# A change to a kernel

A Trainium2 kernel in raw Bass. Each change is traced through the code before it is run; then its result is given, and at the end why.

## The inputs

From the reference program:

~~~python
kernel_name = 'mk_xattn_ffn_d4_seqx_r8_9ecff3'
~~~

The reference program's inputs, by name, type and shape:

~~~text
x: float32 [16, 64, 128]
ctx_1024: float32 [16, 64, 128]
fside_1x16xSxS2_0: float32 [1, 16, 64, 64]
mask_BxS2_if0: int32 [16, 64]
mask_Bx1xSxS2_ik1: int32 [16, 1, 64, 64]
L0_xattn_Wq: float32 [128, 128]
L0_xattn_bq: float32 [128]
L0_xattn_Wk: float32 [128, 128]
L0_xattn_bk: float32 [128]
L0_xattn_Wv: float32 [128, 128]
L0_xattn_bv: float32 [128]
L0_xattn_Wo: float32 [128, 128]
L0_xattn_bo: float32 [128]
L0_ffn_gate_w: float32 [128, 8]
L0_ffn_gate_b: float32 [8]
L0_ffn_rw1: float32 [8, 128, 256]
L0_ffn_rb1: float32 [8, 256]
L0_ffn_rw2: float32 [8, 128, 256]
L0_ffn_rb2: float32 [8, 256]
L0_ffn_rw3: float32 [8, 256, 128]
L0_ffn_rb3: float32 [8, 128]
L0_ffn_sw1: float32 [2, 128, 256]
L0_ffn_sb1: float32 [2, 256]
L0_ffn_sw2: float32 [2, 128, 256]
L0_ffn_sb2: float32 [2, 256]
L0_ffn_sw3: float32 [2, 256, 128]
L0_ffn_sb3: float32 [2, 128]
L1_xattn_wqg: float32 [128]
L1_xattn_bqg: float32 [128]
L1_xattn_wkg: float32 [128]
L1_xattn_bkg: float32 [128]
L1_xattn_wvg: float32 [128]
L1_xattn_bvg: float32 [128]
L1_xattn_wql: float32 [128]
L1_xattn_bql: float32 [128]
L1_xattn_wkl: float32 [128]
L1_xattn_bkl: float32 [128]
L1_xattn_wvl: float32 [128]
L1_xattn_bvl: float32 [128]
L1_xattn_wp: float32 [128]
L1_xattn_bp: float32 [128]
L1_ffn_weight_q: int8 [128, 128]
L1_ffn_weight_scale: float32 [128]
L1_ffn_bias: float32 [128]
L2_xattn_Wk: float32 [128, 128]
L2_xattn_bk: float32 [128]
L2_xattn_Wv: float32 [128, 128]
L2_xattn_bv: float32 [128]
L2_xattn_Wq: float32 [128, 128]
L2_xattn_bq: float32 [128]
L2_xattn_Woff: float32 [80, 128]
L2_xattn_boff: float32 [80]
L2_xattn_Wo: float32 [128, 128]
L2_xattn_bo: float32 [128]
L2_ffn_scores: float32 [512, 8]
L2_ffn_expert_weights: float32 [512, 2]
L2_ffn_expert_indices: int32 [512, 2]
L2_ffn_w1: float32 [8, 128, 512]
L2_ffn_w2: float32 [8, 512, 128]
L2_ffn_bias: float32 [128]
L3_xattn_W_q: float32 [128, 128]
L3_xattn_b_q: float32 [128]
L3_xattn_W_k: float32 [128, 128]
L3_xattn_b_k: float32 [128]
L3_xattn_W_v: float32 [128, 128]
L3_xattn_b_v: float32 [128]
L3_xattn_W_o: float32 [128, 128]
L3_xattn_b_o: float32 [128]
L3_ffn_w_gate: float32 [384, 128]
L3_ffn_w_up: float32 [384, 128]
L3_ffn_w_down: float32 [128, 384]
~~~

## The kernel

This version passes the check below. Parts that the changes do not touch are left out, as marked.

~~~python
from contextlib import ExitStack
import numpy as np
import concourse.bass as bass
from concourse import mybir
P = 128
B, S, D = 16, 64, 128
T = B * S
NT = T // P
H, HD = 16, 8
NK = 5
NE, NSH, TOPK, FH = 8, 2, 2, 256
T2 = 512
# ... lines 13 to 21 left out
ROWS = ["L0_xattn_bv", "L0_xattn_bo", "L1_xattn_wqg", "L1_xattn_wql", "L1_xattn_bqg", "L1_xattn_bql",
# ... lines 23 to 28 left out
MATS = ["L0_xattn_Wq", "L0_xattn_Wk", "L0_xattn_Wv", "L0_xattn_Wo",
# ... lines 30 to 32 left out
C_ID = 0
# ... lines 34 to 36 left out
C_IOTA = C_REF + S
C_ONES = C_IOTA + NE
C_END = C_ONES + 64
def shape_constants():
# ... lines 41 to 48 left out
    ones = c[:, C_ONES:C_ONES + 64].reshape(P, 2, 4, HD)
    for par in range(2):
        for h2 in range(2):
# ... lines 52 to 63 left out
def over(ap, axis, n):
    wide = ap.unsqueeze(axis)
    shape = list(wide.shape)
    shape[axis] = n
    return wide.broadcast_to(shape)
def build(nc, A, out):
    ctx = ExitStack()
    with ctx:
        def sb(name, shape, dt=F32):
            return ctx.enter_context(nc.sbuf_tensor(name, shape, dt))
        def sem(name):
            return ctx.enter_context(nc.semaphore(name))
        V, G, PE, AC = nc.vector, nc.gpsimd, nc.tensor, nc.scalar
        const = sb("const", [P, C_END])
        rows = sb("rows", [P, len(ROWS), D])
        cols = sb("cols", [P, NC_EXP + 4 * NQ + 2])
        mats = sb("mats", [P, len(MATS), D])
        woff = sb("woff", [P, 2, S])
# ... lines 82 to 85 left out
        ctx_tm = sb("ctx_tm", [P, NT, D])
        stats = sb("stats", [P, NT, 6])
        mv = sb("mv", [P, NT, 2])
# ... lines 89 to 94 stand in the diff
        def row(name):
            return rows[:, ROWS.index(name), :]
        def col(name):
            i = COLS.index(name)
            return cols[:, i:i + 1]
        def mat(name):
            return mats[:, MATS.index(name), :]
        ident = const[:, C_ID:C_ID + P]
        dve_chain, pool_chain = sem("dve_chain"), sem("pool_chain")
        chained = {"dve": 0, "pool": 0}
        def dve_link(ins):
            chained["dve"] += 1
            ins.then_inc(dve_chain, 1)
            V.wait_ge(dve_chain, chained["dve"])
        def dve_mark(ins):
            chained["dve"] += 1
            ins.then_inc(dve_chain, 1)
            return chained["dve"]
        def pool_link(ins):
# ... lines 114 to 122 stand in the diff
        b3 = sb("b3", [NQ, D])
        gate_w = sb("gate_w", [P, NE])
        gate_b = sb("gate_b", [P, NE])
# ... lines 126 to 128 left out
        block = ctx.enter_context(nc.Block())
        first_mats = 4
        mats0_in = sem("mats0_in")
        @block.sync
        def _(sp):
            x_rows = A["x"].rearrange("(j p) d -> p j d", p=P)
            for k in range(2):
                sp.dma_start(x_tm[:, 4 * k:4 * k + 4], x_rows[:, 4 * k:4 * k + 4]).then_inc(x_in[k], 16)
            sp.dma_start(const[:], A["const"]).then_inc(const_in, 16)
            sp.dma_start(cols[:], A["cols"]).then_inc(cols_in, 16)
            sp.dma_start(rows[:, 0:2], A["rows"][0:2].partition_broadcast(P)).then_inc(rows0_in, 16)
            sp.wait_ge(ctxf_in, 16)
            sp.wait_ge(const_in, 16)
            sp.dma_start(w1, A["moe0_w1"]).then_inc(moe0_in, 16)
            sp.dma_start(w2, A["moe0_w2"]).then_inc(moe0_in, 16)
            sp.dma_start(w3, A["moe0_w3"]).then_inc(moe0_in, 16)
# ... lines 145 to 165 stand in the diff
        shift = sb("shift", [P, NT])
        ON_DVE = 5
        def tile_stats(j):
            return V.bn_stats(stats[:, j, :], x_tm[:, j, :])
        def layernorm(feature_major=True, between=None):
# ... lines 171 to 174 left out
            def _(dve):
                if n == 0:
                    for j in range(NT):
                        if j % 4 == 0:
                            dve.wait_ge(x_in[j // 4], 16)
# ... lines 180 to 214 left out
            if feature_major:
                @block.tensor
                def _(pe):
                    if n == 0:
                        pe.wait_ge(const_in, 16)
                    for k in range(2):
# ... lines 221 to 224 left out
                        for j in range(4):
                            ins = PE.transpose(ps[:, 4 + k, 128 * j:128 * j + 128], h_tm[:, 4 * k + j, :], ident)
# ... lines 227 to 237 left out
        k_fm = sb("k_fm", [P, T])
        q_fm = sb("q_fm", [P, T])
# ... lines 240 to 246 stand in the diff
        masks = arena[:, 9216:9728].bitcast(I32).rearrange("p (j k) -> p j k", j=NT)
        seen = arena[:, 9728:10240].rearrange("p (j k) -> p j k", j=NT)
        seen_scale = arena[:, 7168:7680].rearrange("p (j k) -> p j k", j=NT)
        seen_bias = l2buf[:].rearrange("p (j h k) -> p j h k", j=NT, h=H)
        def keys_values(n, layer, wk, wv, bq, bk, bv, masked, work, banks, ready, keys=None):
            s = lambda name: sem(f"{layer}_{name}")
            k_ps, k_sb = keys or (s("k_ps"), s("k_sb"))
            kx_ready = s("kx")
            v_ps, v_sb, vx_ready, bq_ok = s("v_ps"), s("v_sb"), s("vx"), s("bq")
            vdup = work[:, 0:2048].rearrange("p (i b e) -> p i b e", i=4, b=4)
# ... lines 257 to 268 left out
            def expand_keys(dve):
                dve.wait_ge(k_sb, 2)
                for k in range(2):
                    src = over(k_fm[:, 512 * k:512 * k + 512].rearrange("p (b k) -> p b k", b=8), 2, 4)
                    hm = over(over(const[:, C_HM:C_HM + 4], 2, S), 1, 8)
# ... lines 274 to 280 stand in the diff
            def guard_values(dve, half):
                dve.wait_ge(v_sb, 4)
                guard(vdup[:, 2 * half:2 * half + 2].rearrange("p i b e -> p (i b e)"), 1024, work[:, 2048:5120])
                if half == 1:
                    V.sem_inc(v_sb, 1)
# ... lines 286 to 303 stand in the diff
                if layer == "L0":
# ... lines 305 to 311 stand in the diff
                if not keys:
                    pe.wait_ge(k_sb, 2)
                for g in range(4):
                    if g >= nb:
                        pe.wait_ge(v_sb, g - nb + 1)
                    for b in range(4):
                        for h2 in range(2):
                            ins = PE.matmul(ps[64 * h2:64 * h2 + 64, banks[g % nb], 128 * b:128 * b + 128],
                                            ctx_fm[:, (4 * g + b) * S:(4 * g + b + 1) * S], mat(wv),
# ... lines 321 to 323 left out
            def _(act):
                ready(act)
                act.wait_ge(cols_in, 16)
# ... lines 327 to 331 left out
            def _(dve):
                ready(dve)
                dve.wait_ge(const_in, 16)
                dve.wait_ge(cols_in, 16)
                V.tensor_scalar(bqs[:, int(masked):int(masked) + 1], col(bq), 1.0 if masked else SCALE, None,
                                ALU.mult).then_inc(bq_ok, 1)
            return (kx_ready, vx_ready, bq_ok, guard), (evacuate, guard_keys, expand_keys, guard_values, spread_values, v_sb)
        def attention(n, layer, wq, wo, bo, prepared, masked, bm_ready=None):
            if masked:
                kx_ready, vx_ready, bq_ok, guard = prepared
            else:
                kx_ready, vx_ready, bq_ok, v_sb = prepared
            s = lambda name: sem(f"{layer}_{name}")
            bo_added = s("bo_added")
# ... lines 346 to 358 stand in the diff
                def _(pe):
                    pe.wait_ge(x_done, n)
                    for k in range(2):
                        wait_h_fm(pe, k)
                        PE.matmul(ps[:, 6 + k, :], mat(wq), h_fm[:, 512 * k:512 * k + 512],
# ... lines 364 to 377 left out
            else:
                @block.gpsimd
                def _(pool):
                    wait_h_tm(pool)
                    pool.wait_ge(rows0_in, 16)
                    pool.wait_ge(v_sb, 4)
                    G.tensor_tensor(x_tm[:], x_tm[:], over(row(bo), 1, NT), ALU.add).then_inc(bo_added, 1)
            @block.tensor
            def _(pe):
                pe.wait_ge(q_ok if masked else q_sb, 1)
                pe.wait_ge(kx_ready, 1)
                def scores(t):
                    if t == NT // 2:
                        pe.wait_ge(q_ok if masked else q_sb, 2)
                    if t == NT // 2 and not masked:
                        pe.wait_ge(kx_ready, 2)
                    if t == 1 and not masked:
                        pe.wait_ge(v_sb, 2)
# ... lines 396 to 406 left out
                def transposes(j):
                    pe.wait_ge(clean if masked else exp_ready, j + 1)
                    if j == 0 and not masked:
                        pe.wait_ge(v_sb, 4)
                    for k in range(2):
                        if j >= 1:
                            pe.wait_ge(pt_ready, 2 * (j - 1) + k + 1)
                        for c in range(4):
                            ins = PE.transpose(ps[:, 4 + k, 128 * c:128 * c + 128],
                                               prob[j % 3][:, (4 * k + c) * 128:(4 * k + c + 1) * 128], ident)
                        ins.then_inc(ptT_ready, 1)
# ... lines 418 to 438 stand in the diff
                        transposes(t - 1)
                    if 0 <= t - 2 < NT:
                        weigh_values(t - 2)
# ... lines 442 to 456 stand in the diff
                    if 0 <= t - 1 < NT:
                        j = t - 1
                        if j >= 2:
                            act.wait_ge(o_ready, j - 1)
                        for k in range(2):
# ... lines 462 to 472 stand in the diff
                        pr3 = prob[j % 3].rearrange("p (h k) -> p h k", h=H)
                        G.tensor_tensor(pr3, pr3, over(mx[:, j % 2], 2, S), ALU.subtract).then_inc(sub_ready, 1)
            @block.vector
            def _(dve):
                if masked:
                    dve.wait_ge(bm_ready, NT)
                for t in range(NT + 5):
                    if t < NT:
# ... lines 481 to 486 left out
                        if masked:
# ... lines 488 to 496 left out
                        else:
# ... lines 498 to 503 left out
                            for g in range(2):
                                dve.wait_ge(dve_chain, marks[g])
                                V.tensor_tensor(pr[:, g::2], sc[g], over(mx4[:, g::2], 3, S), ALU.subtract)\
# ... lines 507 to 509 left out
                    if 0 <= t - 1 < NT and masked:
                        j = t - 1
                        dve.wait_ge(exp_ready, j + 1)
                        V.tensor_scalar(prob[j % 3], prob[j % 3], 0.0, None, ALU.max).then_inc(clean, 1)
                    if 0 <= t - 3 < NT:
# ... lines 515 to 526 stand in the diff
                            dve.wait_ge(bo_added, 1)
                        dve.wait_ge(y_ready, j + 1)
                        V.tensor_tensor(x_tm[:, j], x_tm[:, j], ps[:, 7, 0:128], ALU.add).then_inc(y_added, 1)
                    if 0 <= t - 5 < NT:
                        dve.wait_ge(y_added, t - 4)
# ... lines 532 to 534 left out
        def first_keys_values():
            s = lambda name: sem(f"L0_{name}")
            k_ps, k_sb, kx_ready = s("k_ps"), s("k_sb"), s("kx")
            v_ps, v_sb, vx_ready, bq_ok = s("v_ps"), s("v_sb"), s("vx"), s("bq")
            vdup = arena[:, 7168:9216].rearrange("p (i b e) -> p i b e", i=4, b=4)
            v_banks = (2, 3, 4, 5)
            @block.tensor
            def _(pe):
                pe.wait_ge(mats0_in, 16)
                pe.wait_ge(ctxf_in, 16)
# ... lines 545 to 547 left out
            def keep_keys(act):
                act.wait_ge(cols_in, 16)
# ... lines 550 to 555 left out
            def _(pe):
                def values(g):
# ... lines 558 to 563 left out
                values(0)
                values(1)
                pe.wait_ge(k_sb, 2)
                for k in range(2):
                    wait_h_fm(pe, k)
                    PE.matmul(ps[:, 6 + k, :], mat("L0_xattn_Wq"), h_fm[:, 512 * k:512 * k + 512],
                              start=True, stop=True).then_inc(l0_q_ps, 1)
                values(2)
                values(3)
            @block.scalar
            def _(act):
                act.wait_ge(bq_ok, 1)
                for k in range(2):
                    act.wait_ge(l0_q_ps, k + 1)
                    AC.activation(q_fm[:, 512 * k:512 * k + 512], ps[:, 6 + k, :], ACT.Identity,
# ... lines 579 to 594 stand in the diff
                dve.wait_ge(cols_in, 16)
                V.tensor_scalar(bqs[:, 0:1], col("L0_xattn_bq"), SCALE, None, ALU.mult).then_inc(bq_ok, 1)
                for k in range(2):
                    dve.wait_ge(k_sb, k + 1)
                    src = k_fm[:, 512 * k:512 * k + 512].rearrange("p (b k) -> p b k", b=8)
                    for h in range(4):
                        ins = V.tensor_scalar(kx[:, 8 * k:8 * k + 8, h], src, const[:, C_HM + h:C_HM + h + 1], None, ALU.mult)
                    ins.then_inc(kx_ready, 1)
                dve.wait_ge(rows0_in, 16)
                for g in range(4):
                    dve.wait_ge(v_ps, g + 1)
                    V.tensor_tensor(vdup[:, g], ps[:, v_banks[g], :].rearrange("p (b e) -> p b e", b=4),
                                    over(row("L0_xattn_bv"), 1, 4), ALU.add).then_inc(v_sb, 1)
            return kx_ready, vx_ready, bq_ok, v_sb
        l0_q_ps, l0_q_sb = sem("L0_q_ps"), sem("L0_q_sb")
        l0 = first_keys_values()
        attention(0, "L0", "L0_xattn_Wq", "L0_xattn_Wo", "L0_xattn_bo", l0, False)
        def moe0(n):
            s = lambda name: sem(f"moe0_{name}")
# ... lines 614 to 616 left out
            up_ps, silu_ok, glu_ok, y_ps, y_added = s("up_ps"), s("silu"), s("glu"), s("y_ps"), s("y_added")
# ... lines 618 to 659 left out
            def _(pe):
# ... lines 661 to 675 left out
                def down(u):
                    e, half = units[u]
                    pe.wait_ge(glu_ok, 2 * u + 2)
                    if u >= 2:
                        pe.wait_ge(y_added, u - 1)
# ... lines 681 to 709 left out
            def _(act):
                for u, (e, half) in enumerate(units):
# ... lines 712 to 719 left out
                    if u == SHARED + 1:
                        for k in range(2):
                            act.wait_ge(gT_ps, k + 1)
                            AC.activation(gT[:, 512 * k:512 * k + 512], ps[0:NQ, 6 + k, :], ACT.Copy).then_inc(gT_ok, 1)
            @block.vector
            def _(dve):
# ... lines 726 to 728 left out
                def accumulate(u):
# ... lines 730 to 733 left out
                    if u >= 2:
                        dve.wait_ge(y_added, u - 1)
# ... lines 736 to 740 left out
                    ins.then_inc(y_added, 1)
                for u, (e, half) in enumerate(units):
# ... lines 743 to 755 left out
                    if u == SHARED + 1:
                        dve.wait_ge(y_added, SHARED - 1)
# ... lines 758 to 766 left out
                dve.wait_ge(y_added, len(units) - 1)
                all_stats(range(4))
                accumulate(len(units) - 1)
                dve.wait_ge(y_added, len(units))
                all_stats(range(4, NT))
                V.sem_inc(x_done, 1)
# ... lines 773 to 793 stand in the diff
        @block.gpsimd
        def _(pool):
            pool.wait_ge(scales_ok, 1)
            pool_link(G.tensor_tensor(blocks, blocks, over(winv[:], 2, 32), ALU.mult))
            pool_link(G.tensor_scalar(blocks, blocks, MAGIC, -MAGIC, ALU.add, ALU.add))
            G.tensor_tensor(blocks, blocks, over(wsc[:], 2, 32), ALU.mult).then_inc(wq_ok, 1)
# ... lines 800 to 828 stand in the diff
                pool.wait_ge(kg_ok, 2 * i + 1)
                G.tensor_tensor(ka[:, i], ka[:, i], over(row(f"L1_xattn_bk{name}"), 1, NT), ALU.add)\
                    .then_inc(kg_ok, 1)
        @block.scalar
        def _(act):
            act.wait_ge(cols_in, 16)
            act.wait_ge(ctxf_in, 16)
# ... lines 836 to 840 left out
        def keys_values_l2(pe, banks):
            wkv = mats[:, MATS.index("L2_xattn_Wk"):MATS.index("L2_xattn_Wk") + 2, :].rearrange("p a b -> p (a b)")
            bkv = over(rows[0:1, ROWS.index("L2_xattn_bk"):ROWS.index("L2_xattn_bk") + 2, :]
# ... lines 844 to 855 left out
        def keys_values_l2_blocks(act, banks):
            act.wait_ge(cleared, KV_CLEAR)
            for bank in banks:
                act.wait_ge(kv_ps, bank + 1)
                for b in range(2):
                    r = slice(S * b, S * b + S)
                    for v in range(2):
                        src = ps[r, 6 + bank % 2, :].rearrange("p (j v h d) -> p j v h d", j=2, v=2, h=H)[:, :, v]
                        ins = AC.activation(kv[r, 2 * bank:2 * bank + 2, :, v, b, :], src, ACT.Copy)
                    ins.then_inc(kv_ok, 1)
        def channel_attention(n):
            s = lambda name: sem(f"chan_{name}")
# ... lines 868 to 885 left out
            def _(pe):
                pe.wait_ge(wq_ok, 1)
                pe.wait_ge(x_done, n)
                for k, (bank, c0, c1) in enumerate(weight_banks):
                    if k == 2:
                        pe.wait_ge(wT_ok, 1)
                    for c in range(c0, c1):
                        ins = PE.transpose(ps[:, bank, P * (c - c0):P * (c - c0) + P], wn[:, c, :], ident)
                    ins.then_inc(wT_ps, 1)
# ... lines 895 to 904 left out
                pe.wait_ge(wT_ok, 3)
# ... lines 906 to 918 left out
            def _(dve):
                for i in range(sets):
# ... lines 921 to 931 left out
                    dve.wait_ge(cleared, AB_CLEAR)
# ... lines 933 to 947 left out
            def _(act):
                for k, (bank, c0, c1) in enumerate(weight_banks):
                    act.wait_ge(wT_ps, k + 1)
                    AC.activation(wT[:, c0:c1, :].rearrange("p c k -> p (c k)"), ps[:, bank, 0:P * (c1 - c0)], ACT.Copy)\
                        .then_inc(wT_ok, 1)
                for i in range(sets):
                    act.wait_ge(sub_ok, i + 1)
                    AC.activation(at[:, B * i:B * i + B], at[:, B * i:B * i + B], ACT.Exp,
# ... lines 956 to 962 stand in the diff
        l3_keys = (sem("L3_k_ps"), sem("L3_k_sb"))
        def int8_linear(n):
            s = lambda name: sem(f"int8_{name}")
# ... lines 966 to 970 left out
            y = arena[:, 2048:3072].rearrange("p (j c) -> p j c", j=NT)
            xq = arena[:, 3072:3584].bitcast(BF16).rearrange("p (j c) -> p j c", j=NT)
# ... lines 973 to 983 stand in the diff
                dve_link(V.tensor_reduce(am, h_tm[:], AX.X, ALU.max, apply_absolute_value=True))
                dve_link(V.tensor_scalar(xs, am, 1e-6, 1.0 / 127.0, ALU.max, ALU.mult))
                dve_link(V.reciprocal(inv, xs))
# ... lines 987 to 990 left out
                for k in range(2):
                    r = slice(4 * k, 4 * k + 4)
# ... lines 993 to 1018 left out
            def _(act):
                keys_values_l2_blocks(act, (2, 3))
                act.wait_ge(xT_ps, 1)
                AC.activation(xT, ps[:, 0, :].bitcast(BF16), ACT.Copy).then_inc(xT_ok, 1)
        int8_linear(3)
        def deformable(n):
            s = lambda name: sem(f"def_{name}")
# ... lines 1026 to 1046 left out
            parts = [v.bitcast(BF16).rearrange("p (i c) -> p i c", i=3) for v in (l2buf[:, 3840:4608], v4[:, 3136:3904])]
# ... lines 1048 to 1083 left out
            def keep_positions(act, k):
                hg, c = MOVES[k]
                act.wait_ge(mv_ps, k + 1)
                AC.activation(ixm[:, hg, c], ps[:, 3, c], ACT.Copy).then_inc(ix_ok, 1)
# ... lines 1088 to 1102 left out
            def positions(eng, E, link, g, pairs, done):
# ... lines 1104 to 1108 left out
                eng.wait_ge(scales_ok, 2)
# ... lines 1110 to 1124 left out
                E.tensor_tensor(parts[g][:, 2, c], t, parts[g][:, 1, c], ALU.subtract).then_inc(done, 1)
# ... lines 1126 to 1130 left out
            def _(dve):
                positions(dve, V, dve_link, 0, slice(0, 4), parts_ok)
                dve.wait_ge(qt_ps, 1)
                for c in range(4):
                    src = ps[:, c // 2, 256 * (c % 2):256 * (c % 2) + 256].rearrange("p (b h d) -> p h b d", b=2, h=H)
# ... lines 1136 to 1216 left out
            def _(act):
                def spread_q(hg):
# ... lines 1219 to 1221 left out
                    src = over(qt[:, :, 4 * hg:4 * hg + 4].rearrange("p i h b d -> p i (h b d)"), 2, NK)
                    dst = qx[:, hg % 2].rearrange("p (i k h) c -> p i k (h c)", i=4, k=NK)
                    AC.activation(dst, src, ACT.Copy, scale=qscale).then_inc(qx_ok, 1)
                def absolute(u, c):
# ... lines 1226 to 1229 left out
                    AC.activation(hats[:, u % 2, 2 * c:2 * c + 2, :].rearrange("p r c -> p (r c)"), ps[:, m % 3, :],
                                  ACT.Abs, bias=const[:, C_NEGM:C_NEGM + 1]).then_inc(abs_ok, 1)
# ... lines 1232 to 1240 left out
                def keep_values(w):
# ... lines 1242 to 1245 left out
                    src = ps[:, 6:8, 0:320].rearrange("p k (r c) -> p k r c", c=32)[:, :, :, 16:32]
                    dst = sv[:, hg % 2, 20 * jp:20 * jp + 20].rearrange("p (k r) c -> p k r c", k=2)
                    AC.activation(dst, src, ACT.Copy).then_inc(v_ok, 1)
# ... lines 1249 to 1267 left out
                for b in range(2):
                    src = cxn[:].rearrange("p i g (h b d) -> p i (g h) b d", h=4, b=2)[:, :, :, b, :]
                    ins = AC.activation(cx[:, :, b, :].rearrange("p i (h d) -> p i h d", h=H), src, ACT.Copy)
                ins.then_inc(cx_ok, 1)
                for k in range(2):
                    act.wait_ge(cT_ps, k + 1)
                    dst = o_fm[:, 512 * k:512 * k + 512].rearrange("p (i t b q) -> p i t b q", i=2, t=2, b=2)
                    src = ps[:, k, :].rearrange("p (i b t q) -> p i t b q", i=2, b=2, t=2)
# ... lines 1276 to 1279 left out
            def _(dve):
# ... lines 1281 to 1290 left out
                def multiply(w):
# ... lines 1292 to 1295 left out
                    src = ps[:, 6:8, 0:320].rearrange("p k (r c) -> p k r c", c=32)[:, :, :, 0:16]
# ... lines 1297 to 1312 left out
                def context(hg):
# ... lines 1314 to 1320 left out
                    values = sv[:, hg % 2].rearrange("p r (b d) -> p (r b) d", b=2)
# ... lines 1322 to 1351 left out
        def _(pe):
            pe.wait_ge(picks_ok, 1)
        deformable(4)
        moe2_in = sem("moe2_in")
        bias_in, bm_ready, bm_done = sem("bias_in"), sem("bias_seen"), sem("bias_ready")
# ... lines 1357 to 1360 left out
        def moe2(n, beside_experts, beside_gelu):
            s = lambda name: sem(f"moe2_{name}")
            up_ps, g_ok, y_ps, y_added, gates_ok = s("up_ps"), s("gelu"), s("y"), s("y_added"), s("gates")
# ... lines 1364 to 1369 left out
            def _(dve):
# ... lines 1371 to 1385 left out
                for e in range(NE):
                    dve.wait_ge(y_ps, e + 1)
                    if e >= 1:
                        dve.wait_ge(y_added, e)
# ... lines 1390 to 1393 left out
                    ins.then_inc(y_added, 1)
                    beside_experts(dve, e)
                dve.wait_ge(y_added, NE)
# ... lines 1397 to 1401 left out
            def _(pe):
# ... lines 1403 to 1412 left out
                def down(e):
                    pe.wait_ge(g_ok, 4 * e + 4)
                    if e >= 2:
                        pe.wait_ge(y_added, e - 1)
# ... lines 1417 to 1436 left out
        def _(sp):
            sp.wait_ge(x_done, 2)
            sp.dma_start(m2w1, A["moe2_w1"]).then_inc(moe2_in, 16)
            sp.dma_start(m2w2, A["moe2_w2"]).then_inc(moe2_in, 16)
            sp.dma_start(idx[:], A["moe2_idx"]).then_inc(moe2_in, 16)
            sp.dma_start(gw[:], A["moe2_gw"]).then_inc(moe2_in, 16)
# ... lines 1443 to 1449 stand in the diff
            sp.dma_start(masks, A["attn_mask"].rearrange("(j p) k -> p j k", p=P)).then_inc(bias_in, 16)
            for b in range(2):
                sp.dma_start(bias[S * b:S * b + S].rearrange("p (h k) -> p h k", h=H),
                             A["attn_bias"].rearrange("h q k -> q h k")).then_inc(bias_in, 16)
        def free_after_5(eng):
            eng.wait_ge(x_done, 5)
        l3, (evacuate, guard_keys, expand_keys, guard_values, spread_values, l3_v_sb) = keys_values(
            6, "L3", "L3_xattn_W_k", "L3_xattn_W_v", "L3_xattn_b_q", "L3_xattn_b_k", "L3_xattn_b_v",
            True, l2buf[:, 0:5120], (6, 7, 3, 2), free_after_5, keys=l3_keys)
        seen_order = (7, 6, 5, 4, 3, 2, 1, 0)
        def beside_experts(dve, e):
# ... lines 1461 to 1469 left out
            if e == 3:
# ... lines 1471 to 1476 left out
                V.tensor_scalar(pen, seen, 1e4, -1e4, ALU.mult, ALU.add)
                V.tensor_scalar(seen_scale, seen, SCALE, None, ALU.mult)
                dve_link(V.tensor_tensor(bias, bias, tmp, ALU.add))
            if e in (4, 5, 6):
                if e == 6:
                    dve.wait_ge(l3[1], 4)
                for j in seen_order[3 * (e - 4):3 * (e - 3)]:
                    V.tensor_tensor(seen_bias[:, j], bias.rearrange("p (h k) -> p h k", h=H),
                                    over(seen[:, j], 1, H), ALU.mult).then_inc(bm_ready, 1)
        @block.gpsimd
        def _(pool):
            pen = arena[:, 7680:8192].rearrange("p (j k) -> p j k", j=NT)
            for i, j in enumerate(seen_order):
                pool.wait_ge(bm_ready, i + 1)
                G.tensor_tensor(seen_bias[:, j], seen_bias[:, j], over(pen[:, j], 1, H), ALU.add)\
# ... lines 1492 to 1498 stand in the diff
        def ffn3(n):
            s = lambda name: sem(f"ffn3_{name}")
# ... lines 1501 to 1529 left out
            def _(pe):
                def maximum(m):
                    pe.wait_ge(col_ok, m + 1)
                    PE.matmul(ps[:, 7, 0:P], amax.broadcast_to([P, P]), ident, start=True, stop=True).then_inc(all_ps, 1)
                maximum(X)
                pe.wait_ge(wT_ok, 3)
# ... lines 1536 to 1657 left out
        out_done = sem("out_done")
        @block.sync
        def _(sp):
            for k in range(2):
                sp.wait_ge(halves_done, k + 1)
                sp.dma_start(out.rearrange("(j p) d -> p j d", p=P)[:, 4 * k:4 * k + 4], x_tm[:, 4 * k:4 * k + 4])\
                    .then_inc(out_done, 16)
            sp.wait_ge(out_done, 32)
def kernel(**inputs):
# ... lines 1667 to 1677 left out
    woff = np.zeros((P, 2, S), np.float32)
# ... lines 1679 to 1708 left out
    arrays, A = {}, {}
    for name, v in send.items():
        v = np.ascontiguousarray(v)
        arrays[f"in_{name}"] = v
        A[name] = nc.dram_tensor(f"in_{name}", v.shape, mybir.dt.from_np(v.dtype), kind="ExternalInput").ap()
# ... lines 1714 to 1717 left out
~~~

## The check

Each version is built for the chip and then run in the instruction-level simulator with its race detector on. The run must end, and the outputs must be finite and agree with the reference within bounds. A version can fail by a data race, a semaphore race, a deadlock, NaN or inf, wrong values, a read of memory that it has not written, or a refusal by the build. The simulator fills memory that was never written with NaN and refuses most reads of bytes that still belong to an earlier tile.

## Change 1, to the kernel above

~~~diff
--- before.py
+++ after.py
@@ -89,6 +89,7 @@
         rstd = sb("rstd", [P, NT])
         kexp = sb("kexp", [P, B * 4 * S])
         v4 = sb("v4", [P, B * 8 * 32])
+        VC = 2 * HD + 2
         arena = sb("arena", [P, 10240])
         weights = sb("weights", [P, 8192])
         ps = ctx.enter_context(nc.psum_tensor("ps", [P, 8, 512], F32))
@@ -114,9 +115,9 @@
             chained["pool"] += 1
             ins.then_inc(pool_chain, 1)
             G.wait_ge(pool_chain, chained["pool"])
-        x_in, const_in, ctxf_in, ctxt_in = [sem("x_in0"), sem("x_in1")], sem("const_in"), sem("ctxf_in"), sem("ctxt_in")
-        rows_in, cols_in, mats_in = sem("rows_in"), sem("cols_in"), sem("mats_in")
-        rows0_in = sem("rows0_in")
+        x_in, const_in, ctxf_in, rest_in = [sem("x_in0"), sem("x_in1")], sem("const_in"), sem("ctxf_in"), sem("rest_in")
+        cols_in, rows0_in = sem("cols_in"), sem("rows0_in")
+        REST = 16 * 11
         moe0_in = sem("moe0_in")
         x_done = sem("x_done")
         hf_ready = sem("hf_ready")
@@ -145,21 +146,29 @@
             sp.dma_start(b3[:], A["moe0_b3"]).then_inc(moe0_in, 16)
             sp.dma_start(gate_w[:], A["gate_w"]).then_inc(moe0_in, 16)
             sp.dma_start(gate_b[:], A["gate_b"].partition_broadcast(P)).then_inc(moe0_in, 16)
-            sp.dma_start(rows[:, 2:], A["rows"][2:].partition_broadcast(P)).then_inc(rows_in, 16)
-            sp.dma_start(ctx_tm[:], A["ctx"].rearrange("(j p) d -> p j d", p=P)).then_inc(ctxt_in, 16)
-            sp.dma_start(mats[:, first_mats:], A["mats"][:, first_mats:]).then_inc(mats_in, 16)
-            sp.dma_start(woff[:], A["woff"]).then_inc(mats_in, 16)
+            sp.dma_start(rows[:, 2:], A["rows"][2:].partition_broadcast(P)).then_inc(rest_in, 16)
+            sp.dma_start(ctx_tm[:], A["ctx"].rearrange("(j p) d -> p j d", p=P)).then_inc(rest_in, 16)
+            sp.dma_start(mats[:, first_mats:], A["mats"][:, first_mats:]).then_inc(rest_in, 16)
+            sp.dma_start(woff[:], A["woff"]).then_inc(rest_in, 16)
         @block.scalar
         def _(act):
             act.dma_start(mats[:, 0:first_mats], A["mats"][:, 0:first_mats]).then_inc(mats0_in, 16)
             act.dma_start(ctx_fm[:], A["ctx_fm"]).then_inc(ctxf_in, 16)
         cleared = sem("cleared")
-        V4_CLEAR, KV_CLEAR, AB_CLEAR, V4_CLEAR_AGAIN = 1, 2, 3, 4
+        V4_CLEAR, KV_CLEAR, AB_CLEAR, V4_CLEAR_AGAIN = 3, 4, 5, 8
+        def clear_values(pool, cleared_so_far):
+            values = v4[:, 0:B * 8 * VC].rearrange("p (b m) -> p b m", m=VC)
+            G.memset(values, 0.0).then_inc(cleared, 1)
+            pool.wait_ge(cleared, cleared_so_far + 1)
+            for h2 in range(2):
+                r = slice(S * h2, S * h2 + S)
+                G.memset(values[r, :, 2 * HD + h2:2 * HD + h2 + 1], 1.0).then_inc(cleared, 1)
+            pool.wait_ge(cleared, cleared_so_far + 3)
         table, table_set = sb("table", [P, 2]), sem("table_set")
         @block.gpsimd
         def _(pool):
             G.memset(table[:], 1.0).then_inc(table_set, 1)
-            G.memset(v4[:], 0.0).then_inc(cleared, 1)
+            clear_values(pool, 0)
         n_sub, n_fm = [0], [0]
         stat_ready, std_ready, tr_ready = sem("var"), sem("std"), sem("hT")
         shift_ready, h_first, h_rest = sem("shift"), sem("h_first"), sem("h_rest")
@@ -240,7 +249,7 @@
         o_fm = sb("o_fm", [P, T])
         SCALE = 1.0 / float(np.sqrt(np.float32(HD)))
         kx = kexp[:].rearrange("p (b h k) -> p b h k", b=B, h=4)
-        vx = v4[:].rearrange("p (b c m) -> p b c m", b=B, c=8)
+        vx = v4[:, 0:B * 8 * VC].rearrange("p (b c m) -> p b c m", b=B, c=8)
         l2buf = sb("l2buf", [P, 8192])
         bqs = sb("bqs", [P, 2])
         bias = arena[:, 8192:9216]
@@ -274,7 +283,7 @@
                     ins = V.tensor_tensor(kx[:, 8 * k:8 * k + 8], src, hm, ALU.mult)
                 ins.then_inc(kx_ready, 1)
             def evacuate(dve, g):
-                dve.wait_ge(rows_in, 16)
+                dve.wait_ge(rest_in, REST)
                 dve.wait_ge(v_ps, g + 1)
                 V.tensor_tensor(vdup[:, g], ps[:, banks[g % nb], :].rearrange("p (b e) -> p b e", b=4),
                                 over(row(bv), 1, 4), ALU.add).then_inc(v_sb, 1)
@@ -286,18 +295,13 @@
             def guard_keys(dve):
                 dve.wait_ge(k_sb, 2)
                 guard(k_fm[:], T, work[:, 2048:5120])
-            def spread_values(act, parts=range(4)):
-                act.wait_ge(v_sb, 5 if masked else 4)
-                act.wait_ge(cleared, V4_CLEAR_AGAIN if masked else V4_CLEAR)
-                for part in parts:
-                    h2, par = part // 2, part % 2
+            def spread_values(act, parts=range(2)):
+                act.wait_ge(v_sb, 5)
+                act.wait_ge(cleared, V4_CLEAR_AGAIN)
+                for h2 in parts:
                     r = slice(64 * h2, 64 * h2 + 64)
-                    c0 = (par * 2 + h2) * HD
-                    for g in range(4):
-                        src = vdup[r, g].rearrange("p b (c h d) -> p b c h d", c=4, h=4)[:, :, :, par * 2 + h2, :]
-                        dst = vx[r, 4 * g:4 * g + 4].rearrange("p b (c t) m -> p b c t m", t=2)[:, :, :, par, c0:c0 + HD]
-                        ins = AC.activation(dst, src, ACT.Copy)
-                    ins.then_inc(vx_ready, 1)
+                    src = vdup[r].rearrange("p i b (c h d) -> p (i b) c h d", c=8, h=2)[:, :, :, h2, :]
+                    AC.activation(vx[r, :, :, HD * h2:HD * h2 + HD], src, ACT.Copy).then_inc(vx_ready, 1)
             @block.tensor
             def _(pe):
                 ready(pe)
@@ -305,7 +309,7 @@
                     pe.wait_ge(ctxf_in, 16)
                     pe.wait_ge(mats0_in, 16)
                 else:
-                    pe.wait_ge(mats_in, 32)
+                    pe.wait_ge(rest_in, REST)
                 for k in range(0 if keys else 2):
                     PE.matmul(ps[:, 6 + k, :], mat(wk), ctx_fm[:, 512 * k:512 * k + 512],
                               start=True, stop=True).then_inc(k_ps, 1)
@@ -346,13 +350,14 @@
             prob = [arena[:, 1024 * i:1024 * i + 1024] for i in range(3)]
             pT = [arena[:, 3072 + 1024 * i:4096 + 1024 * i] for i in range(2)]
             mx = arena[:, 6144:6144 + 32].rearrange("p (i h) -> p i h", i=2)
-            rb = arena[:, 6208:6208 + 128]
-            ones = const[:, C_ONES:C_ONES + 64].rearrange("p (t m) -> p t m", t=2)
+            rb = arena[:, 6208:6208 + 32].rearrange("p (i c h) -> p i c h", i=2, c=8)
+            o_tm = arena[:, 6336:6592].rearrange("p (i f) -> p i f", i=2)
+            o_at = ps[:, 6, 0:8 * VC].rearrange("p (c m) -> p c m", c=8)
             q_ps, q_sb = (s("q_ps"), s("q_sb")) if masked else (l0_q_ps, l0_q_sb)
             q_ok, mx_ready, clean = (s("q_ok"), s("max"), s("clean")) if masked else (None, None, None)
             sc_ready, sc_read, sub_ready, exp_ready = s("scores"), s("scores_read"), s("less_max"), s("exp")
             ptT_ready, pt_ready = s("probsT"), s("probsT_sb")
-            o_ready, rb_ready = s("o_ps"), s("sums")
+            o_ready, rb_ready, ot_ready, oT_ready = s("o_ps"), s("sums"), s("o_tm"), s("o_T")
             of_ready, y_ready, y_added = s("o_fm"), s("y"), s("y_added")
             if masked:
                 @block.tensor
@@ -418,21 +423,26 @@
                 def weigh_values(j):
                     pe.wait_ge(pt_ready, 2 * j + 2)
                     if j == 0:
-                        pe.wait_ge(vx_ready, 4)
+                        pe.wait_ge(vx_ready, 2)
                     else:
-                        pe.wait_ge(of_ready, j)
+                        pe.wait_ge(ot_ready, j)
                     for b in range(2):
                         for c in range(8):
-                            g = c // 2
-                            PE.matmul(ps[32 * g:32 * g + 32, 6, 64 * b:64 * b + 64], vx[:, 2 * j + b, c, :],
-                                      pT[j % 2][:, 128 * c + 64 * b:128 * c + 64 * b + 64],
-                                      start=(c % 2 == 0), stop=(c % 2 == 1))
-                    for c in range(8):
-                        ins = PE.matmul(ps[32 * (c // 2):32 * (c // 2) + 32, 6, 128:256], ones[:, c % 2, :],
-                                        pT[j % 2][:, 128 * c:128 * c + 128], start=(c % 2 == 0), stop=(c % 2 == 1))
+                            ins = PE.matmul(o_at[64 * b:64 * b + 64, c, :], pT[j % 2][:, 128 * c + 64 * b:128 * c + 64 * b + 64],
+                                            vx[:, 2 * j + b, c, :], start=True, stop=True)
                     ins.then_inc(o_ready, 1)
+                def turn_output(j):
+                    pe.wait_ge(ot_ready, j + 1)
+                    if j >= 1:
+                        pe.wait_ge(y_added, j)
+                    PE.transpose(ps[:, 7, 128:256], o_tm[:, j % 2, :], ident).then_inc(oT_ready, 1)
                 scores(0)
-                for t in range(NT + 3):
+                for t in range(NT + 4):
+                    if 0 <= t - 4 < NT:
+                        j = t - 4
+                        pe.wait_ge(of_ready, j + 1)
+                        PE.matmul(ps[:, 7, 0:128], o_fm[:, j * P:j * P + P], mat(wo), start=True, stop=True)\
+                            .then_inc(y_ready, 1)
                     if t + 1 < NT:
                         scores(t + 1)
                     if 0 <= t - 1 < NT and not masked:
@@ -442,15 +452,10 @@
                     if 0 <= t - 1 < NT and masked:
                         transposes(t - 1)
                     if 0 <= t - 3 < NT:
-                        j = t - 3
-                        pe.wait_ge(of_ready, j + 1)
-                        if j >= 1:
-                            pe.wait_ge(y_added, j)
-                        PE.matmul(ps[:, 7, 0:128], o_fm[:, j * P:j * P + P], mat(wo), start=True, stop=True)\
-                            .then_inc(y_ready, 1)
+                        turn_output(t - 3)
             @block.scalar
             def _(act):
-                for t in range(NT + 2):
+                for t in range(NT + 4):
                     if t < NT:
                         act.wait_ge(sub_ready, t + 1)
                         AC.activation(prob[t % 3], prob[t % 3], ACT.Exp).then_inc(exp_ready, 1)
@@ -462,11 +467,15 @@
                             act.wait_ge(ptT_ready, 2 * j + k + 1)
                             AC.activation(pT[j % 2][:, 512 * k:512 * k + 512], ps[:, 4 + k, :], ACT.Copy)\
                                 .then_inc(pt_ready, 1)
+                    if 0 <= t - 3 < NT:
+                        j = t - 3
+                        act.wait_ge(oT_ready, j + 1)
+                        AC.activation(o_fm[:, j * P:j * P + P], ps[:, 7, 128:256], ACT.Copy).then_inc(of_ready, 1)
             if masked:
                 @block.gpsimd
                 def _(pool):
                     wait_h_tm(pool)
-                    pool.wait_ge(rows_in, 16)
+                    pool.wait_ge(rest_in, REST)
                     pool_link(G.tensor_tensor(x_tm[:], x_tm[:], over(row(bo), 1, NT), ALU.add))
                     for j in range(NT):
                         pool.wait_ge(mx_ready, j + 1)
@@ -515,12 +524,14 @@
                         j = t - 3
                         dve.wait_ge(o_ready, j + 1)
                         if masked:
-                            dve_link(V.tensor_scalar(rb, ps[:, 6, 128:256], 1.0, None, ALU.max))
-                            V.reciprocal(rb, rb).then_inc(rb_ready, 1)
+                            dve_link(V.tensor_scalar(rb[:, j % 2], o_at[:, :, 2 * HD:VC], 1.0, None, ALU.max))
+                            V.reciprocal(rb[:, j % 2], rb[:, j % 2]).then_inc(rb_ready, 1)
                         else:
-                            V.reciprocal(rb, ps[:, 6, 128:256]).then_inc(rb_ready, 1)
+                            V.reciprocal(rb[:, j % 2], o_at[:, :, 2 * HD:VC]).then_inc(rb_ready, 1)
                         dve.wait_ge(rb_ready, j + 1)
-                        V.tensor_tensor(o_fm[:, j * P:j * P + P], ps[:, 6, 0:128], rb, ALU.mult).then_inc(of_ready, 1)
+                        V.tensor_tensor(o_tm[:, j % 2].rearrange("p (c h d) -> p c h d", c=8, h=2),
+                                        o_at[:, :, 0:2 * HD].rearrange("p c (h d) -> p c h d", h=2),
+                                        over(rb[:, j % 2], 3, HD), ALU.mult).then_inc(ot_ready, 1)
                     if 0 <= t - 4 < NT:
                         j = t - 4
                         if j == 0 and not masked:
@@ -579,16 +590,12 @@
                                   bias=bqs[:, 0:1], scale=SCALE).then_inc(l0_q_sb, 1)
                 AC.activation(table[:, 1:2], table[:, 0:1], ACT.Exp)
                 act.wait_ge(cleared, V4_CLEAR)
-                for part in range(4):
-                    h2, par = part // 2, part % 2
+                for g in range(4):
+                    act.wait_ge(v_sb, g + 1)
+                for h2 in range(2):
                     r = slice(64 * h2, 64 * h2 + 64)
-                    c0 = (par * 2 + h2) * HD
-                    for g in range(4):
-                        act.wait_ge(v_sb, g + 1)
-                        src = vdup[r, g].rearrange("p b (c h d) -> p b c h d", c=4, h=4)[:, :, :, par * 2 + h2, :]
-                        dst = vx[r, 4 * g:4 * g + 4].rearrange("p b (c t) m -> p b c t m", t=2)[:, :, :, par, c0:c0 + HD]
-                        ins = AC.activation(dst, src, ACT.Copy)
-                    ins.then_inc(vx_ready, 1)
+                    src = vdup[r].rearrange("p i b (c h d) -> p (i b) c h d", c=8, h=2)[:, :, :, h2, :]
+                    AC.activation(vx[r, :, :, HD * h2:HD * h2 + HD], src, ACT.Copy).then_inc(vx_ready, 1)
             @block.vector
             def _(dve):
                 dve.wait_ge(const_in, 16)
@@ -773,21 +780,21 @@
         wn = sb("wn", [P, 9, P])
         wT = sb("wT", [P, 9, P])
         halves_done = sem("halves_done")
-        ffn3_in, scales_ok, wq_ok, wT_ps, wT_ok = (sem("ffn3_in"), sem("scales"), sem("ffn3_w"), sem("ffn3_wT_ps"),
+        scales_ok, wq_ok, wT_ps, wT_ok = (sem("scales"), sem("ffn3_w"), sem("ffn3_wT_ps"),
                                                     sem("ffn3_wT"))
         blocks = wn[:].rearrange("p c (g i) -> p (c g) i", i=32)
         wsc, winv = sb("wsc", [P, 36]), sb("winv", [P, 36])
         @block.sync
         def _(sp):
             for i, name in enumerate(("w_gate", "w_up")):
-                sp.dma_start(wn[:, 3 * i:3 * i + 3, :], A[name].rearrange("(c p) i -> p c i", p=P)).then_inc(ffn3_in, 16)
-            sp.dma_start(wn[:, 6:9, :], A["w_down"].rearrange("p (c i) -> p c i", c=3)).then_inc(ffn3_in, 16)
+                sp.dma_start(wn[:, 3 * i:3 * i + 3, :], A[name].rearrange("(c p) i -> p c i", p=P)).then_inc(rest_in, 16)
+            sp.dma_start(wn[:, 6:9, :], A["w_down"].rearrange("p (c i) -> p c i", c=3)).then_inc(rest_in, 16)
         def input_scales(dve):
-            dve.wait_ge(ffn3_in, 48)
+            dve.wait_ge(rest_in, REST)
             dve_link(V.tensor_reduce(wsc[:], blocks, AX.X, ALU.max, apply_absolute_value=True))
             dve_link(V.tensor_scalar(wsc[:], wsc[:], 1.0 / 7.0, 1e-12, ALU.mult, ALU.max))
             V.reciprocal(winv[:], wsc[:]).then_inc(scales_ok, 1)
-            dve.wait_ge(mask_in, 32)
+            dve.wait_ge(rest_in, REST)
             dve_link(V.tensor_reduce(sinv[:], mask_sb[:], AX.X, ALU.add))
             dve_link(V.tensor_scalar(sign[:], sinv[:], -1.0, float(S - 1), ALU.mult, ALU.add))
             V.reciprocal(sinv[:], sign[:]).then_inc(scales_ok, 1)
@@ -800,29 +807,28 @@
         mask_sb = sb("mask_sb", [P, NT, S], I32)
         picks_b = sb("picks_b", [P, 26, P], BF16)
         sign, sinv = sb("sign", [P, NT]), sb("sinv", [P, NT])
-        mask_in, picks_in, picks_ok = sem("mask_in"), sem("picks_in"), sem("picks_ok")
+        picks_ok = sem("picks_ok")
         kv_ps, kv_ok = sem("def_kv_ps"), sem("def_kv")
         kv = kexp[:].rearrange("p (j h v b d) -> p j h v b d", j=NT, h=H, v=2, b=2)
         @block.sync
         def _(sp):
-            sp.dma_start(l2buf[:, 0:26 * P], A["picks"]).then_inc(picks_in, 16)
+            sp.dma_start(l2buf[:, 0:26 * P], A["picks"]).then_inc(rest_in, 16)
             for b in range(2):
                 sp.dma_start(mask_sb[S * b:S * b + S],
-                             A["mask"].rearrange("(j b) s -> b j s", b=2)[b].partition_broadcast(S)).then_inc(mask_in, 16)
+                             A["mask"].rearrange("(j b) s -> b j s", b=2)[b].partition_broadcast(S)).then_inc(rest_in, 16)
         ab = l2buf[:, 0:4096].rearrange("p (m c) -> p m c", c=P)
         ka = l2buf[:, 4096:6144].rearrange("p (s j c) -> p s j c", s=2, j=NT)
         va = l2buf[:, 6144:8192].rearrange("p (s t) -> p s t", s=2)
         kg_ok, vg_ok = sem("chan_k"), sem("chan_v")
         @block.gpsimd
         def _(pool):
-            pool.wait_ge(picks_in, 16)
+            pool.wait_ge(rest_in, REST)
             G.tensor_copy(picks_b[:].rearrange("p a b -> p (a b)"), l2buf[:, 0:26 * P]).then_inc(picks_ok, 1)
             pool.wait_ge(x_done, 1)
             G.memset(kexp[:], 0.0).then_inc(cleared, 1)
             pool.wait_ge(picks_ok, 1)
             G.memset(l2buf[:, 0:4096], 0.0).then_inc(cleared, 1)
-            pool.wait_ge(ctxt_in, 16)
-            pool.wait_ge(rows_in, 16)
+            pool.wait_ge(rest_in, REST)
             for i, name in enumerate(("g", "l")):
                 G.tensor_tensor(ka[:, i], ctx_tm[:], over(row(f"L1_xattn_wk{name}"), 1, NT), ALU.mult)\
                     .then_inc(kg_ok, 1)
@@ -956,7 +962,6 @@
                                   scale=float(D) ** -0.5).then_inc(e_ok, 1)
                 keys_values_l2_blocks(act, (0, 1))
         channel_attention(2)
-        wq8_in = sem("wq8_in")
         wq8 = sb("wq8", [P, P], I32)
         wq8b = sb("wq8b", [P, P], BF16)
         ident_b = sb("ident_b", [P, P], BF16)
@@ -973,11 +978,11 @@
             xT = arena[:, 3584:4096].bitcast(BF16)
             @block.sync
             def _(sp):
-                sp.dma_start(wq8[:], A["wq8"]).then_inc(wq8_in, 16)
+                sp.dma_start(wq8[:], A["wq8"]).then_inc(rest_in, 16)
             layernorm(feature_major=False)
             @block.vector
             def _(dve):
-                dve.wait_ge(wq8_in, 16)
+                dve.wait_ge(rest_in, REST)
                 V.tensor_copy(wq8b[:], wq8[:])
                 V.tensor_copy(ident_b[:], ident)
                 wait_h_tm(dve)
@@ -1443,7 +1448,7 @@
         @block.gpsimd
         def _(pool):
             pool.wait_ge(x_done, 5)
-            G.memset(v4[:], 0.0).then_inc(cleared, 1)
+            clear_values(pool, AB_CLEAR)
         @block.sync
         def _(sp):
             sp.wait_ge(x_done, 5)
@@ -1492,7 +1497,7 @@
                     .then_inc(bm_done, 1)
         def beside_gelu(act, e):
             if e >= 5:
-                spread_values(act, {5: (0, 1), 6: (2,), 7: (3,)}[e])
+                spread_values(act, {5: (0,), 6: (1,), 7: ()}[e])
         moe2(5, beside_experts, beside_gelu)
         layernorm()
         attention(6, "L3", "L3_xattn_W_q", "L3_xattn_W_o", "L3_xattn_b_o", l3, True, bm_done)
~~~

### Trace

1. Inventory, in the diff's order.
 - `VC = 18` is added.
 - Five load semaphores become `rest_in` with `REST = 16 * 11`.
 - The `cleared` levels become 3, 4, 5 and 8, and `clear_values` replaces two whole memsets of `v4`.
 - `vx` becomes 16 x 8 x 18 floats.
 - `spread_values` and the L0 copy go from four parts to two.
 - `rb` shrinks. `o_tm` (arena 6336:6592) and `o_at` (bank 6, columns 0:144) are new, with semaphores `ot_ready` and `oT_ready`.
 - PE produces token-major output and `turn_output` transposes it into bank 7, columns 128:256. ACT copies that to `o_fm`. The y matmul moves to t-4, and the PE and ACT loops run NT+4.
 - DVE normalizes into `o_tm`.
 - The waits on the mask, picks, wq8, ffn3, ctx and rows loads move to REST, and `beside_gelu` is re-split.

2. Does `REST` match the increments? rows, ctx_tm, mats and woff give 4. w_gate, w_up and w_down give 3, total 7. picks gives 1, two masks give 2, wq8 gives 1, total 11. 11 x 16 = 176. Every printed wait is for 176, so a mixture of partial completions cannot meet it.

3. Can a REST wait block the issue of one of the eleven? The printed sync stream waits only for `ctxf_in` and `const_in`, fed by the ACT queue and an earlier sync load. Then come the wn, picks, mask and wq8 loads. The `x_done, 2` wait stands after wq8. Pool waits for REST before `x_done, 1`, but no printed wait makes the eleven loads depend on Pool. Sync lines in the omitted parts cannot be judged.

4. `cleared` by hand. The first memset gives 1 and Pool waits for 1. The two ones-memsets give 3 and Pool waits for 3. kexp gives 4, l2buf gives 5. The second `clear_values(pool, AB_CLEAR)` gives 6, waits for 6, ends at 8 and waits for 8. The constants 3, 4, 5 and 8 agree. The overlapping zero and one writes are separated by the completion wait.

5. Are all bytes of `vx` written? 16*8*18 = 2304 of 4096 are zeroed. Rows 0:64 get 1.0 in column 16, rows 64:128 in column 17, the other rows keep 0. ACT fills columns `HD*h2` to +8 in rows of half h2. The printed later `v4` range, 3136:3904, is `parts`, written by `positions`. Other uses in omitted lines cannot be judged.

6. Indices of the spread. `vdup[r]` is [64,4,4,128]; e = c*16+h*8+d, so `h2` selects head 2c+h2. Source and destination are both [64,16,8,8]. Three free dimensions, starts at partition 0 or 64. L0 waits for `v_sb` 1 to 4 before the copies. PE's remaining values(2) and values(3) use banks 4 and 5 and do not need ACT's spread, so no wait loop arises.

7. The product. A transposed block c has partitions (h2,k) and columns (b,q). The lhsT slice is [128,64], rhs `vx` is [128,18], the output is 64 partitions from 64b by 18 columns. It equals v-weighted sums for heads 2c and 2c+1, then their two probability sums. All 16 matmuls have start=True and stop=True with disjoint outputs. The Trainium skill's PSUM page says a start clears bits and not data; none accumulates later, so the cleared bits are harmless.

8. DVE shapes. `rb[:, j%2]` is [128,8,2], matching `o_at[:, :, 16:18]`. `over(...,3,8)` gives [128,8,2,8], matching numerator and output. One tensor input is in PSUM. The clamp to 1.0 is linked before the reciprocal and `rb_ready` before the multiply. o_tm columns are head*8+d, so the transpose gives feature rows by token columns, as `mat(wo)` takes it.

9. Does bank 7 collide? Three parties use it: PE writes, ACT reads 128:256, DVE reads 0:128. For j=1: y(0) is issued at PE t=4, DVE adds it, and `turn_output(1)` waits `y_added, 1`. Then ACT waits `oT_ready, 2`, and y(1) waits `of_ready, 2`; DVE waits `y_ready, 2`. The accesses are a strict chain. For j=0, the query data in bank 7 is read before `scores(4)` passes its wait for 2, issued at t=3 ahead of `turn_output(0)`.

10. Bank 6 reuse: `weigh_values(j)` waits `ot_ready, j`, after both the sums and the numerator of j-1 are read. For j=0 the query half 0 has been read by the first `q` wait. This closes.

11. Is there a wait cycle? At t=5, PE issues y(1), needing of(1) from ACT t=4, which needs turn(1) from PE t=4. turn(1) needs o_tm(1) and y_added 1, both in DVE t=4. DVE t=4 needs o(1), from PE t=3, and y(0), first in PE t=4. PE t=5 weigh(3) needs ot for tile 2, made in DVE t=5 after clean(4) when masked. Clean(4) needs exp(4), at the head of ACT t=4, which precedes ACT's copy of o_fm(1). No edge returns. At t=0..2 the new pieces are skipped.

12. Last trips: PE turn(7) at t=10 and y(7) at t=11, both under 12. ACT copies tile 7 at t=10. DVE multiplies at 10 and adds at 11, under 13. Counts for y, ot, oT and of all reach 8.

13. Is `o_tm` overwritten too early? Slot 0 for j=2 is written in DVE t=5. DVE t=4 waited `y_ready, 1`, which follows of 1 and therefore the transpose of tile 0. `rb` slot 0 is similarly safe through `ot_ready`, the weigh wait and `o_ready`. Its ranges 6208:6240 and 6336:6592 stay clear of mx at 6144:6176, pT ending 5120 and vdup at 7168. Omitted users of that arena range are undecided by print.

14. L3: `beside_gelu` runs half 0 at e=5, half 1 at e=6 and nothing at e=7. The function waits `v_sb, 5` and level 8, and `vx_ready` reaches 2, the value weigh_values waits for. The second clearing follows `x_done, 5`, and ACT's writes follow it.

15. Weighing: no fault follows from the printed lines. The riskiest new access is the transpose into bank 7 beside y, closed by `pe.wait_ge(y_added, j)` and `pe.wait_ge(of_ready, j + 1)`. Residual risk lies in omitted users of `v4` and the arena. The forecast is a pass.

Verdict before the run: it passes the check (chance of passing: 86 in 100).

### Result

The version deadlocked.

~~~text
DeadlockException: Deadlock detected!
simulate(): machine quiescent with 31 timeline(s) still parked — deadlock:
  core 0 I-3770: parked on SemWait { wait: SyncWait { sync_type: semaphore, id: 208, ant_name: Some("bias_seen"), wait_mode: sem_ge_imm, wait_value: Some(7), wait_reg: None }, receive_overhead_ns: 35 }
  core 0 I-3940: parked on SemWait { wait: SyncWait { sync_type: semaphore, id: 213, ant_name: Some("L3_vx"), wait_mode: sem_ge_imm, wait_value: Some(4), wait_reg: None }, receive_overhead_ns: 7 }
  core 0 I-4268: parked on SemWait { wait: SyncWait { sync_type: semaphore, id: 115, ant_name: Some("var"), wait_mode: sem_ge_imm, wait_value: Some(7), wait_reg: None }, receive_overhead_ns: 8 }
[cut]
~~~

## Trying a fix

Instruction I-3940 is parked on `L3_vx` for at least 4. That semaphore is `vx_ready` of layer L3, which `l3[1]` names, and `beside_experts` still has `dve.wait_ge(l3[1], 4)` at `e == 6`. The new `spread_values` increments it once per half: half 0 at `e` 5, half 1 at `e` 6, total 2. Step 14 counted 2 but looked only at `weigh_values`. DVE stops with six `bias_seen` increments made (three each at `e` 4 and 5), so the wait for 7 in I-3770 is likely the Pool's bias loop. The `var` wait is likely downstream; the message is cut.

The wait protects `vdup`, `l2buf` columns 0:2048, until ACT has read it, because `seen_bias` for j = 1 and 0 overwrites those columns. It must ask for both halves, hence 2. Adding increments would leave a false count. No other printed wait asks `vx_ready` for 4.

~~~diff
--- before.py
+++ after.py
@@ -1485,5 +1485,5 @@
             if e in (4, 5, 6):
                 if e == 6:
-                    dve.wait_ge(l3[1], 4)
+                    dve.wait_ge(l3[1], 2)
                 for j in seen_order[3 * (e - 4):3 * (e - 3)]:
                     V.tensor_tensor(seen_bias[:, j], bias.rearrange("p (h k) -> p h k", h=H),
~~~

Both ACT copies are counted before DVE overwrites `vdup`, so the read stays ordered before the write, and the second copy is issued at `e` 6 without needing the last two `seen_bias` products. `bias_seen` can then reach 8 and release Pool. The remaining risk is the masked L3 attention, which likely had not run yet: its longer PE and ACT loops, bank 7 sharing and `rb` clamp. Their printed waits close without a cycle, so a pass is likely. Chance of passing: 88 in 100.

The patched version passed the check.

The run confirms the cause: with this one wait at 2 the patched version passed, though it was not run on a chip. The patch cures the fault. Two increments cover both reads of `vdup`, so the last two `seen_bias` products stay ordered behind them, and no part of the change is given up. The ACT loop that calls `beside_gelu` is in left-out lines, so the print alone does not prove that the second copy needs nothing from DVE after the wait; the run, which ended, bears that out. That the L3 attention had likely not run before the hang remains a guess, but the pass covers it too.

## Why change 1 failed

The rule that decides the case comes from the code: a `wait_ge` passes only if the increments of its semaphore reach its value. Before the change, `spread_values` ran over four parts and gave one increment for each, so a wait for 4 meant that every read of `vdup` was complete.

A chip would hang too: the Trainium skill's page on debugging hangs names unsatisfiable semaphore waits as a cause. Not run on a chip.

The trace in hindsight. Step 14 missed the fault. Its count of 2 for `vx_ready` is right, but it compared that count only with "the value weigh_values waits for", as if `weigh_values` were the only consumer. The second consumer is printed under an index instead of a name. The return line `return (kx_ready, vx_ready, bq_ok, guard), ...` and the unpacking `l3, (evacuate, ...) = keys_values(` show which semaphore `l3[1]` is. Comparing its wait value with the total from step 14 would have shown the hang before the run.

In the passing kernel that wait was met by four increments, through `{5: (0, 1), 6: (2,), 7: (3,)}`.

Step 11 looked for a wait cycle only inside `attention`. An unreachable count needs no cycle. Step 15's statement that no fault follows from the printed lines is therefore false.

The recounts of `REST` as 176 in step 2 and of `cleared` as 3, 4, 5 and 8 in step 4 hold. Step 1 miscounts the merged load semaphores: seven become `rest_in` (`ctxt_in`, `rows_in`, `mats_in`, `ffn3_in`, `mask_in`, `picks_in` and `wq8_in`), not five. That slip does not affect the count of eleven loads. The patched version changes one wait value and passes, so the run showed no second fault.

To carry over. When a change alters how often a semaphore is incremented, compare every wait on it with the new total and with the work that the counted increments now cover, including waits that reach it through a returned tuple such as `l3[1]`. A value above the total hangs, and a value that now covers less work than before can pass too early.
